# A change to a kernel

A Trainium2 kernel in raw Bass. Each change is traced through the code before it is run; then its result is given, and at the end why.

## The inputs

The reference program's inputs, by name, type and shape:

~~~text
L0_attn_a_x: float32 [2, 1024, 128]
L0_attn_a_Wq_w: float32 [128, 128]
L0_attn_a_Wq_b: float32 [128]
L0_attn_a_Wk_w: float32 [128, 128]
L0_attn_a_Wk_b: float32 [128]
L0_attn_a_Wv_w: float32 [128, 128]
L0_attn_a_Wv_b: float32 [128]
L0_attn_a_Wo_w: float32 [128, 128]
L0_attn_a_Wo_b: float32 [128]
L0_attn_b_norm_weight: float32 [128]
L0_attn_b_w_q: float32 [128, 128]
L0_attn_b_w_k: float32 [128, 128]
L0_attn_b_w_v: float32 [128, 128]
L0_attn_b_w_f: float32 [128, 128]
L0_attn_b_gnorm_weight: float32 [128]
L0_attn_b_w_o: float32 [128, 128]
L0_ffn_Wqkv: float32 [6, 128, 3072]
L0_ffn_q_scale: float32 [6, 64]
L0_ffn_k_scale: float32 [6, 64]
L0_ffn_Wo: float32 [6, 1024, 128]
L0_ffn_ln_g: float32 [6, 128]
L0_ffn_ln_b: float32 [6, 128]
L0_ffn_W1: float32 [6, 128, 682]
L0_ffn_b1: float32 [6, 682]
L0_ffn_W2: float32 [6, 341, 128]
L0_ffn_b2: float32 [6, 128]
~~~

## The kernel

This version passes the check below. Parts that the changes do not touch are left out, as marked.

~~~python
from contextlib import ExitStack
import concourse.bass as bass
from concourse import mybir
F32 = mybir.dt.float32
BF16 = mybir.dt.bfloat16
F32R = mybir.dt.float32r
ALU = mybir.AluOpType
ACT = mybir.ActivationFunctionType
AX = mybir.AxisListType
P = 128
B, T, D = 2, 1024, 128
N = B * T
CH = 512
NC = N // CH
LN_EPS = 1e-5
HA = 16
QB = T // P
DEPTH, HEADS, DH, WIN = 6, 16, 64, 32
INNER = HEADS * DH
PAIRS = HEADS // 2
BLK = 64
NB = CH // BLK
KEYS = BLK + WIN
QK_SCALE = 8.0
FI = int(D * 4 * 2 / 3)
FT = -(-FI // P)
FR = FI - (FT - 1) * P
HG, DG = 4, 32
KK = P // DG
KG = DG // KK
NEG = -1e30
SS_SCALE = 2.0 ** 16
SS_EPS = 1e-24 * SS_SCALE
SS_BACK = 8 * 0.6931471805599453
ONE = 1
def pipelined(eng, per, count, lag, slot, peel_last=False):
    def run(it, first=False, end=False):
        for j in range(lag if end else per):
            def unit(k, j=j):
                back, jj = divmod(j - k, per)
                if (first and back < 0) or (end and back >= 0):
                    return None
                return it + back, jj
            slot(j, unit)
    assert lag <= per
    run(0, first=True)
    with eng.Fori(1, count - 1 if peel_last else count) as it:
        run(it)
    if peel_last:
        run(count - 1)
    run(count, end=True)
def hybrid_kernel(nc, w, c, out):
    ctx = ExitStack()
    scope = [ctx]
    def sb(name, shape, dt=F32):
        return scope[0].enter_context(nc.sbuf_tensor(name, shape, dt))
    def sem(name):
        return ctx.enter_context(nc.semaphore(name))
    with ctx:
        bank = [ctx.enter_context(nc.psum_tensor(f"bank{i}", [P, CH], F32)) for i in range(4)]
        wide = [ctx.enter_context(nc.psum_tensor(f"wide{i}", [P, 2 * CH], F32)) for i in range(2)]
# ... lines 62 to 74 left out
        def cs(k):
            return slice(k * CH, (k + 1) * CH)
# ... lines 77 to 109 left out
        eps_set = sem("eps_set")
        with ExitStack() as inner:
            scope[0] = inner
            xtok = sb("xtok", [P, N // P, D])
            with nc.Block() as block:
                @block.sync
                def _(sp):
                    for n, (dst, src) in enumerate(((ident[:, :], c["ident"]), (identb[:, :], c["identb"]),
                                                    (jmean[:, :], c["jmean"]))):
                        sp.dma_start(dst, src).then_inc(const_ld, 16)
                    sp.dma_start(xtok[:, :, :], w["L0_attn_a_x"].rearrange("b (n p) d -> p (b n) d", p=P))\
                        .then_inc(x_ld, 16)
                @block.tensor
                def _(pe):
                    pe.wait_ge(const_ld, 48)
                    pe.wait_ge(x_ld, 16)
                    for k in range(NC):
                        for i in range(4):
                            m = pe.transpose(bank[k][:, i * P:(i + 1) * P], xtok[:, 4 * k + i, :], ident[:, :])
                        m.then_inc(tin_mm, 1)
                @block.scalar
                def _(act):
                    for k in range(NC):
                        act.wait_ge(tin_mm, k + 1)
                        act.activation(xT[:, cs(k)], bank[k][:, :], ACT.Copy).then_inc(tin_cp, 1)
                @block.vector
                def _(dve):
                    dve.memset(ln_eps[:, :], LN_EPS).then_inc(eps_set, 1)
                    dve.memset(ss_eps[:, :], SS_EPS).then_inc(eps_set, 1)
                    dve.memset(ss_back[:, :], SS_BACK).then_inc(eps_set, 1)
            scope[0] = ctx
        stage_a(nc, w, c, sem, bank, wide, xT, y, ident, identb, ln_pe, ln_act, ln_dve, cs, 0)
        S = stack_semaphores(sem)
# ... lines 143 to 147 left out
        out_mm, out_cp, out_st = sem("out_mm"), sem("out_cp"), sem("out_st")
        with ExitStack() as inner:
            scope[0] = inner
            otok = sb("otok", [P, N // P, D])
            with nc.Block() as block:
                @block.tensor
                def _(pe):
                    for k in range(NC):
                        for i in range(4):
                            m = pe.transpose(bank[k][:, i * P:(i + 1) * P],
                                             xT[:, (4 * k + i) * P:(4 * k + i + 1) * P], ident[:, :])
                        m.then_inc(out_mm, 1)
                @block.scalar
                def _(act):
                    for k in range(NC):
                        act.wait_ge(out_mm, k + 1)
                        act.activation(otok[:, 4 * k:4 * k + 4, :],
                                       bank[k][:, :].rearrange("p (i d) -> p i d", i=4), ACT.Copy).then_inc(out_cp, 1)
                @block.sync
                def _(sp):
                    ov = out.rearrange("b (n p) d -> p (b n) d", p=P)
                    for k in range(NC):
                        sp.wait_ge(out_cp, k + 1)
                        sp.dma_start(ov[:, 4 * k:4 * k + 4, :], otok[:, 4 * k:4 * k + 4, :]).then_inc(out_st, 16)
                    sp.wait_ge(out_st, 16 * NC)
            scope[0] = ctx
def stage_a(nc, w, c, sem, bank, wide, xT, y, ident, identb, ln_pe, ln_act, ln_dve, cs, ln_call):
    with ExitStack() as st:
        def sb(name, shape, dt=F32):
            return st.enter_context(nc.sbuf_tensor(name, shape, dt))
# ... lines 178 to 199 left out
        def hT(k):
            return y[:, cs(k)]
        with nc.Block() as block:
            @block.sync
            def _(sp):
                for i, nm in enumerate("qkvo"):
                    sp.dma_start(wtok[:, i, :], w[f"L0_attn_a_W{nm}_w"]).then_inc(a_ld, 16)
                    sp.dma_start(bias[:, i:i + 1], w[f"L0_attn_a_W{nm}_b"].rearrange("(p a) -> p a", a=1))\
                        .then_inc(a_ld, 16)
                for dst, src in ((hmask[:, :], c["a_hmask"]), (cmask[:, :, :], c["a_cmask"]), (dmask[:, :], c["a_dmask"])):
                    sp.dma_start(dst, src).then_inc(a_ld, 16)
            @block.tensor
            def _(pe):
                ln_pe(pe, ln_call, lambda k: xT[:, cs(k)])
                pe.wait_ge(a_ld, 16 * 11)
                pe.wait_ge(norm_done, 1)
                for i in range(4):
                    m = pe.transpose(bank[0][:, i * P:(i + 1) * P], wtok[:, i, :], ident[:, :])
                m.then_inc(wt_mm, 1)
                pe.wait_ge(wt_cp, 1)
                for k in range(NC):
                    for i in range(3):
                        n = 3 * k + i
                        o = bank[1 + n % 6] if n % 6 > 2 else bank[1 + n % 6][:, :]
                        if n >= 6:
                            pe.wait_ge(pr_cp, n - 5)
                        if i < 2:
                            m = pe.matmul(o, wT[:, i, :], hT(k), start=True, stop=True)
                        else:
                            for t in range(4):
                                m = pe.matmul(o[:, t * P:(t + 1) * P], y[:, (4 * k + t) * P:(4 * k + t + 1) * P],
                                              wT[:, 2, :], start=(t == 0), stop=(t == 3), skip_group_check=True)
                        m.then_inc(pr_mm, 1)
            @block.scalar
            def _(act):
                ln_act(act, ln_call)
                act.wait_ge(wt_mm, 1)
                act.activation(wT[:, :, :], bank[0][:, :].rearrange("p (i d) -> p i d", i=4), ACT.Copy).then_inc(wt_cp, 1)
                for n in range(3 * NC):
                    k, i = divmod(n, 3)
                    src = bank[1 + n % 6] if n % 6 > 2 else bank[1 + n % 6][:, :]
                    act.wait_ge(pr_mm, n + 1)
                    if i < 2:
                        act.activation((qT, kT)[i][:, cs(k)], src, ACT.Identity, bias=bias[:, i:i + 1]).then_inc(pr_cp, 1)
                    else:
                        act.activation(v[:, 4 * k:4 * k + 4, :], src.rearrange("p (t d) -> p t d", t=4), ACT.Copy)\
                            .then_inc(pr_cp, 1)
            @block.vector
            def _(dve):
                dve.memset(zero[:, :], 0.0).then_inc(zero_set, 1)
                ln_dve(dve, ln_call, lambda k: xT[:, cs(k)], hT)
                dve.drain().then_inc(norm_done, 1)
        s_mm, smax_done, exp_done = sem("a_s_mm"), sem("a_smax_done"), sem("a_exp_done")
# ... lines 253 to 259 left out
        LAG = 2
        SC, PR = 2, 4
# ... lines 262 to 266 left out
        def grp(a, n, g, i):
            return n + 1 if a == 0 else 4 * g + i - 3
        with nc.Block() as block:
            @block.tensor
            def _(pe):
                for b in range(B):
                    if b:
                        pe.wait_ge(o_cp, 2 * b)
                        pe.wait_ge(res_done, 2 * b)
                    for a in range(2):
                        pe.matmul(oacc[a][:, :], zero[:, 0:P], zero[:, :], start=True, stop=False, skip_group_check=True)
                    def slot(j, unit, b=b):
                        u = unit(0)
                        if u:
                            n, g, i = at(b, u)
                            s = scores[i % SC]
                            if i == 0:
                                pe.wait_ge(qm_done, g + 1)
                            pe.wait_ge(exp_done, n + 1)
                            for a in range((i + 4) // 4):
                                e = min(CH * (a + 1), P * (i + 1))
                                pe.matmul(s[:, CH * a:e], qm[:, i * P:(i + 1) * P], kT[:, b * T + CH * a:b * T + e],
                                          start=True, stop=False, skip_group_check=True)
                            pe.matmul(s[:, i * P:(i + 1) * P], identb[:, :], dmask[:, :],
                                      start=False, stop=True, skip_group_check=True).then_inc(s_mm, 1)
                        u = unit(LAG)
                        if u:
                            n, g, i = at(b, u)
                            if i == 0:
                                pe.wait_ge(vm_done, g + 1)
                            pe.wait_ge(pn_done, n + 1)
                            for a in range((i + 4) // 4):
                                pe.wait_ge(pt_cp[a], grp(a, n, g, i) - 1)
                                for kb in range(4 * a, min(4 * a + 4, i + 1)):
                                    m = pe.transpose(turned[a][:, (kb % 4) * P:(kb % 4 + 1) * P],
                                                     prob[:, i % PR, kb * P:(kb + 1) * P], ident[:, :])
                                m.then_inc(t_mm[a], 1)
                            for kb in range(i + 1):
                                if kb % 4 == 0:
                                    pe.wait_ge(pt_cp[kb // 4], grp(kb // 4, n, g, i))
                                m = pe.matmul(oacc[i // 4][:, (i % 4) * P:(i % 4 + 1) * P], vm[:, kb, :],
                                              pT[:, i % 2, kb, :], start=False, stop=False, skip_group_check=True)
                            m.then_inc(pv_mm, 1)
                    pipelined(pe, QB, HA, LAG, slot)
                    for a in range(2):
                        pe.wait_ge(o_cp, 2 * b + a + 1)
                        pe.matmul(scores[0][:, a * CH:(a + 1) * CH], wT[:, 3, :], oT[:, a * CH:(a + 1) * CH],
                                  start=True, stop=True).then_inc(wo_mm, 1)
            @block.scalar
            def _(act):
                act.sem_inc(exp_done, SC)
                for b in range(B):
                    def slot(j, unit, b=b):
                        u = unit(0)
                        if u:
                            n, g, i = at(b, u)
                            act.wait_ge(smax_done, n + 1)
                            act.wait_ge(pv_mm, n + 1)
                            e = P * (i + 1)
                            act.activation(prob[:, i % PR, 0:e], scores[i % SC][:, 0:e], ACT.Exp, bias=nmax[:, i % 4:i % 4 + 1],
                                           accum_out=rsum[:, i % 4:i % 4 + 1]).then_inc(exp_done, 1)
                        u = unit(LAG)
                        if u:
                            n, g, i = at(b, u)
                            act.wait_ge(pv_mm, n + 1 + PR - 2)
                            for a in range((i + 4) // 4):
                                k = min(4, i + 1 - 4 * a)
                                act.wait_ge(t_mm[a], grp(a, n, g, i))
                                act.activation(pT[:, i % 2, 4 * a:4 * a + k, :],
                                               turned[a][:, 0:k * P].rearrange("p (k q) -> p k q", k=k), ACT.Copy)\
                                    .then_inc(pt_cp[a], 1)
                    pipelined(act, QB, HA, LAG, slot)
                    act.wait_ge(pv_mm, units * (b + 1) + PR)
                    if b:
                        act.wait_ge(wo_mm, 2 * b)
                    for a in range(2):
                        act.activation(oT[:, a * CH:(a + 1) * CH], oacc[a][:, :], ACT.Identity, bias=bias[:, 2:3])\
                            .then_inc(o_cp, 1)
            @block.gpsimd
            def _(pool):
                pool.sem_inc(pv_mm, PR)
                for b in range(B):
                    with pool.Fori(0, HA) as h:
                        pool.wait_ge(pv_mm, units * b + QB * h + PR)
                        pool.tensor_tensor(vm[:, :, :], v[:, QB * b:QB * b + QB, :],
                                           cmask[:, bass.ds(h, 1), :].broadcast_to([P, QB, D]), ALU.mult).then_inc(vm_done, 1)
            @block.vector
            def _(dve):
                for b in range(B):
                    def slot(j, unit, b=b):
                        u = unit(0)
                        if u:
                            n, g, i = at(b, u)
                            if i == 0:
                                dve.wait_ge(s_mm, n)
                                dve.tensor_scalar(qm[:, :], qT[:, b * T:(b + 1) * T], hmask[:, bass.ds(u[0], 1)], None, ALU.mult)\
                                    .then_inc(qm_done, 1)
                            dve.wait_ge(s_mm, n + 1)
                            dve.wait_ge(exp_done, n + 1)
                            dve.tensor_reduce(nmax[:, i % 4:i % 4 + 1], scores[i % SC][:, 0:P * (i + 1)], AX.X, ALU.max,
                                              negate=True).then_inc(smax_done, 1)
                        u = unit(1)
                        if u:
                            n, g, i = at(b, u)
                            dve.wait_ge(exp_done, n + 1 + SC)
                            dve.reciprocal(rinv[:, i % 4:i % 4 + 1], rsum[:, i % 4:i % 4 + 1]).then_inc(rinv_done, 1)
                            dve.wait_ge(rinv_done, n + 1)
                            dve.tensor_scalar(prob[:, i % PR, 0:P * (i + 1)], prob[:, i % PR, 0:P * (i + 1)],
                                              rinv[:, i % 4:i % 4 + 1], None, ALU.mult).then_inc(pn_done, 1)
                    pipelined(dve, QB, HA, 1, slot)
                    for a in range(2):
                        dve.wait_ge(wo_mm, 2 * b + a + 1)
                        xs = xT[:, b * T + a * CH:b * T + (a + 1) * CH]
                        dve.scalar_tensor_tensor(out=xs, in0=scores[0][:, a * CH:(a + 1) * CH], scalar=bias[:, 3:4], in1=xs,
                                                 op0=ALU.add, op1=ALU.add).then_inc(res_done, 1)
def stack_semaphores(sem):
    names = """ld const_ld zeroed wst_ld wqkv_ready wo_ready ffw_ld q_mm k_mm ssq_mm ssk_mm va_mm vs_ld
            s_mm t_mm pv_mm wo_mm sqq_done sqk_done rlq_done rlk_done rq_done rk_done va_cp exp_done
            pt_cp o_cp pq_done pk_done swap_ld addq_done addk_done qn_done kn_done smax_done ssub_done
            ssum_done rinv_done pn_done y_add y_start shift_done a_mm g_mm gelu_done h_done out_mm y_done
            bias_done x_done"""
    return {n: sem("b_" + n) for n in names.split()}
def stack(rep, ln_call, S, nc, w, c, bank, wide, xT, y, ident, identb, ln_eps, ss_eps, ss_back,
          ln_pe, ln_act, ln_dve, norm_done, cs, cen):
    with ExitStack() as st:
        def sb(name, shape, dt=F32):
            return st.enter_context(nc.sbuf_tensor(f"b{rep}_{name}", shape, dt))
        PAD = BLK
        xs = sb("xs", [P, N])
        rot = sb("rot", [P, 4, T])
        band = sb("band", [P, 2, 4 * KEYS], BF16)
        same = sb("same", [P, P])
        wst = sb("wst", [P, 4, P])
        wqkv = sb("wqkv", [P, 3, P])
        wo = sb("wo", [P, P])
        qks = sb("qks", [P, 2])
        lng = sb("lng", [P, 2])
        w1 = sb("w1", [P, 2, FT * P])
        w2 = sb("w2", [P, FT, P])
        b1 = sb("b1", [P, 2, FT])
        b2 = sb("b2", [P, 1])
        sq = sb("sq", [P, 2, CH])
        rr = sb("rr", [P, 2, 2, CH])
        prc = sb("prc", [P, 2, 2, CH])
        prs = sb("prs", [P, 2, 2, CH])
        sws = sb("sws", [P, 2, 2, CH])
        qd = sb("qd", [P, 2, NB, 2, BLK])
        kr = sb("kr", [P, PAD + T])
        va = sb("va", [P, 1 + N // P, P])
        vs = sb("vs", [P, N // P, P])
        prob = sb("prob", [P, 4, NB, P])
        smx = sb("smx", [P, 2, NB])
        ssm = sb("ssm", [P, 2, NB])
        rinv = sb("rinv", [P, 2, NB])
        pT = sb("pT", [P, 2, 4, P])
        oT = sb("oT", [P, 2, NB, BLK])
        gel = sb("gel", [P, FT, CH])
        hid = sb("hid", [P, 2, FT, CH])
        L0 = DEPTH * rep
        U0 = 32 * L0
        def um(u, l):
            return 32 * l + 4 * u[0] + u[1], u[1]
        def at_bank(i):
            return bank[i] if i >= 4 else bank[i][:, :]
        with nc.Block() as block:
            @block.sync
            def _(sp):
                for dst, src in ((rot[:, :, :], c["rot"]), (band[:, :, :], c["band"]), (same[:, :], c["same_head"])):
                    sp.dma_start(dst, src).then_inc(S["const_ld"], 16)
                with sp.Fori(L0, L0 + DEPTH) as l:
                    li = l - L0
                    def pair_weights(p, sp=sp, l=l, li=li):
                        sp.wait_ge(S["wqkv_ready"], ONE + PAIRS * l + p)
                        sp.wait_ge(S["wo_ready"], ONE + PAIRS * l + p)
                        sp.wait_ge(S["zeroed"], ONE + 9 * (rep + 1))
                        wq = w["L0_ffn_Wqkv"][li, :, :].rearrange("d (i q f) -> d i q f", i=3, f=P)
                        sp.dma_start(wst[:, 0:3, :], wq[:, :, p, :]).then_inc(S["wst_ld"], 16)
                        sp.dma_start(wst[:, 3, :], w["L0_ffn_Wo"][li, bass.ts(p, P), :]).then_inc(S["wst_ld"], 16)
                    pair_weights(0)
                    sp.wait_ge(S["y_done"], ONE + NC * l)
                    sp.wait_ge(S["zeroed"], ONE + 9 * (rep + 1))
                    for i, nm in enumerate(("L0_ffn_q_scale", "L0_ffn_k_scale")):
                        for h in range(2):
                            sp.dma_start(qks[h * DH:(h + 1) * DH, i:i + 1], w[nm][li, :].rearrange("(p a) -> p a", a=1))\
                                .then_inc(S["ld"], 16)
                    f = "L0_ffn_"
                    for a in range(2):
                        sp.dma_start(w1[:, a, 0:FI], w[f + "W1"][li, :, a * FI:(a + 1) * FI]).then_inc(S["ffw_ld"], 16)
                        for i in range(FT):
                            r = P if i < FT - 1 else FR
                            sp.dma_start(b1[0:r, a, i:i + 1], w[f + "b1"][li, a * FI + i * P:a * FI + i * P + r]
                                         .rearrange("(p a) -> p a", a=1)).then_inc(S["ffw_ld"], 16)
                    sp.dma_start(w2[:, 0:FT - 1, :], w[f + "W2"][li, 0:(FT - 1) * P, :].rearrange("(i p) d -> p i d", p=P))\
                        .then_inc(S["ffw_ld"], 16)
                    sp.dma_start(w2[0:FR, FT - 1, :], w[f + "W2"][li, (FT - 1) * P:FI, :]).then_inc(S["ffw_ld"], 16)
                    for dst, nm in ((lng[:, 0:1], "ln_g"), (lng[:, 1:2], "ln_b"), (b2[:, 0:1], "b2")):
                        sp.dma_start(dst, w[f + nm][li, :].rearrange("(p a) -> p a", a=1)).then_inc(S["ffw_ld"], 16)
                    def slot(j, unit, sp=sp, l=l):
                        u = unit(0)
                        if u:
                            U, k = um(u, l)
                            sp.wait_ge(S["pk_done"], ONE + U + 1)
                            for h in range(4):
                                o = h ^ 1
                                sp.dma_start(sws[32 * o:32 * o + 32, k % 2, :, :], prs[32 * h:32 * h + 32, k % 2, :, :])\
                                    .then_inc(S["swap_ld"], 16)
                            sp.wait_ge(S["va_cp"], ONE + U + 1)
                            sp.dma_start(vs[0:BLK, 4 * k:4 * k + 4, :], va[BLK:P, 4 * k:4 * k + 4, :]).then_inc(S["vs_ld"], 16)
                            sp.dma_start(vs[BLK:P, 4 * k:4 * k + 4, :], va[0:BLK, 4 * k + 1:4 * k + 5, :]).then_inc(S["vs_ld"], 16)
                    for j in range(4):
                        slot(j, lambda k, j=j: (0, j))
                    with sp.Fori(1, PAIRS) as p:
                        pair_weights(p)
                        for j in range(4):
                            slot(j, lambda k, j=j: (p, j))
            @block.gpsimd
            def _(pool):
                if rep == 0:
                    for s in S.values():
                        pool.sem_inc(s, ONE)
                for t in (w1[:, :, :], w2[:, :, :], b1[:, :, :], qd[:, :, :, :, :], kr[:, 0:PAD], va[:, 0, :],
                          prob[:, :, :, 0:P - KEYS]):
                    pool.memset(t, 0.0).then_inc(S["zeroed"], 1)
                pool.wait_ge(S["zeroed"], ONE + 9 * rep + 7)
                for b in range(B):
                    pool.memset(xs[BLK:P, b * T:b * T + 1], 0.0).then_inc(S["zeroed"], 1)
                with pool.Fori(L0, L0 + DEPTH) as l:
                    def slot(j, unit, pool=pool, l=l):
                        u = unit(2)
                        if u:
                            U, k = um(u, l)
                            pool.wait_ge(S["rinv_done"], ONE + U + 1)
                            pool.tensor_tensor(prob[:, k, :, P - KEYS:P], prob[:, k, :, P - KEYS:P],
                                               rinv[:, k % 2, :].rearrange("p (b a) -> p b a", a=1).broadcast_to([P, NB, KEYS]),
                                               ALU.mult).then_inc(S["pn_done"], 1)
                        u = unit(0)
                        if u:
                            U, k = um(u, l)
                            pool.wait_ge(S["swap_ld"], ONE + 64 * (U + 1))
                            for i, nm in enumerate(("addq_done", "addk_done")):
                                pool.tensor_tensor(prc[:, k % 2, i, :], prc[:, k % 2, i, :], sws[:, k % 2, i, :], ALU.add)\
                                    .then_inc(S[nm], 1)
                    pipelined(pool, 4, PAIRS, 3, slot)
            @block.tensor
            def _(pe):
                pe.wait_ge(S["const_ld"], ONE + 48 * (rep + 1))
                ln_pe(pe, ln_call, lambda k: xT[:, cs(k)])
                with pe.Fori(L0, L0 + DEPTH) as l:
                    def slot(j, unit, pe=pe, l=l):
                        a, b, d = unit(0), unit(1), unit(3)
                        if a:
                            U, k = um(a, l)
                            X = xs[:, cs(k)]
                            if j == 0:
                                pe.wait_ge(S["wqkv_ready"], ONE + PAIRS * l + a[0] + 1)
                            pe.wait_ge(S["va_cp"], ONE + U)
                            pe.matmul(bank[0][:, :], wqkv[:, 0, :], X, start=True, stop=True).then_inc(S["q_mm"], 1)
                        if d:
                            UD, kd = um(d, l)
                            turn(pe, UD, kd, 0)
                        if a:
                            pe.wait_ge(S["pk_done"], ONE + U)
                            pe.matmul(bank[1][:, :], wqkv[:, 1, :], X, start=True, stop=True).then_inc(S["k_mm"], 1)
                        if d:
                            values(pe, UD, kd, 0)
                        if a:
                            pe.wait_ge(S["sqq_done"], ONE + U + 1)
                            pe.wait_ge(S["y_add"], ONE + UD if d else 32 * l)
                            pe.matmul(bank[2][:, :], same[:, :], sq[:, 0, :], start=True, stop=True).then_inc(S["ssq_mm"], 1)
                        if d:
                            turn(pe, UD, kd, 1)
                        if b:
                            UB, kb = um(b, l)
                            first = kb % 2 == 0
                            pe.wait_ge(S["kn_done"], ONE + UB + 1)
                            pe.wait_ge(S["ssub_done"], ONE + UB)
                            for h in range(2):
                                s = wide[0][:, h * CH:h * CH + 4 * KEYS]
                                pe.matmul(s, identb[:, :], band[:, 0 if first and h == 0 else 1, :],
                                          start=True, stop=False, skip_group_check=True)
                                for i in range(4):
                                    n = 4 * h + i
                                    at = PAD + (kb % 2) * CH + n * BLK - WIN
                                    m = pe.matmul(s[:, i * KEYS:(i + 1) * KEYS], qd[:, kb % 2, n, :, :]
                                                  .rearrange("p h q -> p (h q)"), kr[:, at:at + KEYS],
                                                  start=False, stop=(i == 3), skip_group_check=True)
                            m.then_inc(S["s_mm"], 1)
                        if d:
                            values(pe, UD, kd, 1)
                        if a:
                            pe.wait_ge(S["sqk_done"], ONE + U + 1)
                            pe.wait_ge(S["rlk_done"], ONE + U)
                            pe.matmul(bank[3][:, :], same[:, :], sq[:, 1, :], start=True, stop=True).then_inc(S["ssk_mm"], 1)
                            pe.wait_ge(S["pq_done"], ONE + U + 1)
                            for t in range(4):
                                at = k * CH + t * P
                                m = pe.matmul(bank[0][:, t * P:(t + 1) * P], xs[:, at:at + P], wqkv[:, 2, :],
                                              start=(t == 0), stop=(t == 3), skip_group_check=True)
                            m.then_inc(S["va_mm"], 1)
                        if d:
                            if kd == 0:
                                pe.wait_ge(S["wo_ready"], ONE + PAIRS * l + d[0] + 1)
                            pe.wait_ge(S["o_cp"], ONE + 4 * UD + 4)
                            if a:
                                pe.wait_ge(S["rlq_done"], ONE + U + 1)
                            else:
                                pe.wait_ge(S["rlq_done"], ONE + 32 * l + 32)
                                pe.wait_ge(S["y_add"], ONE + UD)
                            pe.matmul(bank[2][:, :], wo[:, :], oT[:, kd % 2, :, :].rearrange("p b q -> p (b q)"),
                                      start=True, stop=True).then_inc(S["wo_mm"], 1)
                    def turn(pe, UD, kd, h):
                        if h == 0:
                            pe.wait_ge(S["pn_done"], ONE + UD + 1)
                        pe.wait_ge(S["pt_cp"], ONE + 2 * UD + h)
                        for i in range(4):
                            m = pe.transpose(bank[6][:, i * P:(i + 1) * P], prob[:, kd, 4 * h + i, :], ident[:, :])
                        m.then_inc(S["t_mm"], 1)
                    def values(pe, UD, kd, h):
                        pe.wait_ge(S["pt_cp"], ONE + 2 * UD + h + 1)
                        pe.wait_ge(S["o_cp"], ONE + 4 * UD + 2 * h)
                        if h == 0:
                            pe.wait_ge(S["vs_ld"], ONE + 32 * (UD + 1))
                        for i in range(4):
                            n = 4 * h + i
                            v = va[:, 1 + 4 * kd + n // 2, :] if n % 2 else vs[:, 4 * kd + n // 2, :]
                            m = pe.matmul(bank[7][:, i * P:(i + 1) * P], v, pT[:, h, i, :],
                                          start=(i == 0), stop=(i == 3), skip_group_check=True)
                        m.then_inc(S["pv_mm"], 1)
                    pe.wait_ge(S["shift_done"], ONE + 4 * l + 2)
                    pipelined(pe, 4, PAIRS, 3, slot)
                    pe.wait_ge(S["shift_done"], ONE + 4 * l + 4)
                    for name, count in (("va_cp", 32), ("pk_done", 32), ("y_add", 32), ("rlk_done", 32),
                                        ("ssub_done", 32), ("pt_cp", 64), ("o_cp", 128)):
                        pe.wait_ge(S[name], ONE + count * (l + 1))
                    ln_pe(pe, ln_call + 1 + (l - L0), lambda k: xs[:, cs(k)])
                    pe.wait_ge(S["ffw_ld"], ONE + 208 * (l + 1))
                    def up(k, pe=pe, l=l):
                        pe.wait_ge(S["bias_done"], ONE + NC * l + k + 1)
                        for i in range(FT):
                            if k:
                                pe.wait_ge(S["h_done"], ONE + FT * (NC * l + k - 1) + i + 1)
                            for a, nm in enumerate(("a_mm", "g_mm")):
                                pe.matmul(at_bank(2 * i + a), w1[:, a, i * P:(i + 1) * P], cen[:, k, :],
                                          start=True, stop=True).then_inc(S[nm], 1)
                    up(0)
                    for k in range(NC):
                        if k + 1 < NC:
                            up(k + 1)
                        pe.wait_ge(S["h_done"], ONE + FT * (NC * l + k + 1))
                        if k >= 2:
                            pe.wait_ge(S["y_done"], ONE + NC * l + k - 1)
                        for i in range(FT):
                            m = pe.matmul(bank[6 + k % 2], w2[:, i, :], hid[:, k % 2, i, :], start=(i == 0), stop=(i == FT - 1))
                        m.then_inc(S["out_mm"], 1)
            @block.scalar
            def _(act):
                ln_act(act, ln_call)
                with act.Fori(L0, L0 + DEPTH) as l:
                    act.preload_act_table_set("natural_log_exp_and_others")
                    def slot(j, unit, act=act, l=l):
                        a, b, d = unit(0), unit(1), unit(3)
                        def turned(h):
                            act.wait_ge(S["t_mm"], ONE + 2 * UD + h + 1)
                            act.activation(pT[:, h, :, :], bank[6].rearrange("p (i q) -> p i q", i=4), ACT.Copy)\
                                .then_inc(S["pt_cp"], 1)
                        def outputs(h):
                            act.wait_ge(S["pv_mm"], ONE + 2 * UD + h + 1)
                            o = bank[7].rearrange("p (i h q) -> p i h q", i=4, h=2)
                            for e in range(2):
                                act.activation(oT[e * DH:(e + 1) * DH, kd % 2, 4 * h:4 * h + 4, :],
                                               o[e * DH:(e + 1) * DH, :, e, :], ACT.Copy).then_inc(S["o_cp"], 1)
                        def inverse_norm(i, mm, ln, done):
                            act.wait_ge(S[mm], ONE + U + 1)
                            act.activation(rr[:, k % 2, i, :], bank[2 + i][:, :], ACT.Ln, bias=ss_eps[:, 0:1], scale=SS_SCALE)\
                                .then_inc(S[ln], 1)
                            act.wait_ge(S[ln], ONE + U + 1)
                            act.activation(rr[:, k % 2, i, :], rr[:, k % 2, i, :], ACT.Exp, bias=ss_back[:, 0:1], scale=-0.5)\
                                .then_inc(S[done], 1)
                        if a and j == 0:
                            g = PAIRS * l + a[0]
                            act.wait_ge(S["wst_ld"], ONE + 32 * (g + 1))
                            act.wait_ge(S["va_mm"], ONE + 4 * g)
                            act.activation(wqkv[:, :, :], wst[:, 0:3, :], ACT.Copy).then_inc(S["wqkv_ready"], 1)
                        if a and j == 3:
                            g = PAIRS * l + a[0]
                            act.wait_ge(S["wo_mm"], ONE + 4 * g)
                            act.activation(wo[:, :], wst[:, 3, :], ACT.Copy).then_inc(S["wo_ready"], 1)
                        if a:
                            U, k = um(a, l)
                            act.wait_ge(S["q_mm"], ONE + U + 1)
                            act.activation(sq[:, 0, :], bank[0][:, :], ACT.Square).then_inc(S["sqq_done"], 1)
                        if d:
                            UD, kd = um(d, l)
                            turned(0)
                        if a:
                            act.wait_ge(S["k_mm"], ONE + U + 1)
                            act.activation(sq[:, 1, :], bank[1][:, :], ACT.Square).then_inc(S["sqk_done"], 1)
                        if d:
                            outputs(0)
                        if a:
                            inverse_norm(0, "ssq_mm", "rlq_done", "rq_done")
                        if d:
                            turned(1)
                            outputs(1)
                        if b:
                            UB, kb = um(b, l)
                            act.wait_ge(S["ssub_done"], ONE + UB + 1)
                            act.activation(prob[:, kb, :, P - KEYS:P], prob[:, kb, :, P - KEYS:P], ACT.Exp, scale=QK_SCALE)\
                                .then_inc(S["exp_done"], 1)
                        if a:
                            inverse_norm(1, "ssk_mm", "rlk_done", "rk_done")
                            act.wait_ge(S["va_mm"], ONE + U + 1)
                            act.activation(va[:, 4 * k + 1:4 * k + 5, :], bank[0][:, :].rearrange("p (t d) -> p t d", t=4), ACT.Copy)\
                                .then_inc(S["va_cp"], 1)
                    pipelined(act, 4, PAIRS, 3, slot)
                    ln_act(act, ln_call + 1 + (l - L0))
                    for k in range(NC):
# ... lines 684 to 695 left out
            def _(dve):
                dve.wait_ge(S["zeroed"], ONE + 9 * (rep + 1))
                dve.wait_ge(S["const_ld"], ONE + 48 * (rep + 1))
                ln_dve(dve, ln_call, lambda k: xT[:, cs(k)], lambda k: y[:, cs(k)])
                dve.wait_ge(norm_done, NC * (ln_call + 1))
                def shift():
# ... lines 702 to 704 left out
                    dve.tensor_copy(dst[:, :, 1:T], src[:, :, 0:T - 1]).then_inc(S["shift_done"], 1)
                with dve.Fori(L0, L0 + DEPTH) as l:
                    dve.wait_ge(S["y_done"], ONE + NC * l)
                    shift()
                    dve.wait_ge(S["ld"], ONE + 64 * (l + 1))
                    def slot(j, unit, dve=dve, l=l):
                        a, b, c_, d = unit(0), unit(1), unit(2), unit(3)
                        if c_:
                            UC, kc = um(c_, l)
                            dve.wait_ge(S["exp_done"], ONE + UC + 1)
                            dve.tensor_reduce(ssm[:, kc % 2, :], prob[:, kc, :, P - KEYS:P], AX.X, ALU.add)\
                                .then_inc(S["ssum_done"], 1)
                            dve.wait_ge(S["ssum_done"], ONE + UC + 1)
                            dve.reciprocal(rinv[:, kc % 2, :], ssm[:, kc % 2, :]).then_inc(S["rinv_done"], 1)
                        if b:
                            UB, kb = um(b, l)
                            dve.wait_ge(S["addq_done"], ONE + UB + 1)
                            dve.wait_ge(S["rq_done"], ONE + UB + 1)
                            for h in range(2):
                                hs = slice(h * DH, (h + 1) * DH)
                                dve.tensor_tensor(qd[hs, kb % 2, :, h, :],
                                                  prc[hs, kb % 2, 0, :].rearrange("p (n q) -> p n q", n=NB),
                                                  rr[hs, kb % 2, 0, :].rearrange("p (n q) -> p n q", n=NB), ALU.mult)\
                                    .then_inc(S["qn_done"], 1)
                            dve.wait_ge(S["addk_done"], ONE + UB + 1)
                            dve.wait_ge(S["rk_done"], ONE + UB + 1)
                            at = PAD + (kb % 2) * CH
                            dve.tensor_tensor(kr[:, at:at + CH], prc[:, kb % 2, 1, :], rr[:, kb % 2, 1, :], ALU.mult)\
                                .then_inc(S["kn_done"], 1)
                        if a:
                            U, k = um(a, l)
                            t = slice((k % 2) * CH, (k % 2 + 1) * CH)
                            for i, sqd, done in ((0, "sqq_done", "pq_done"), (1, "sqk_done", "pk_done")):
                                dve.wait_ge(S[sqd], ONE + U + 1)
                                for o, r in ((prc, 0), (prs, 1)):
                                    m = dve.scalar_tensor_tensor(out=o[:, k % 2, i, :], in0=bank[i][:, :], scalar=qks[:, i:i + 1],
                                                                 in1=rot[:, 2 * i + r, t], op0=ALU.mult, op1=ALU.mult)
                                m.then_inc(S[done], 1)
                        if b:
                            sc = wide[0][:, :].rearrange("p (h c) -> p h c", h=2)[:, :, 0:4 * KEYS]\
                                .rearrange("p h (i k) -> p h i k", k=KEYS)
                            dve.wait_ge(S["s_mm"], ONE + UB + 1)
                            dve.tensor_reduce(smx[:, kb % 2, :], sc, AX.X, ALU.max).then_inc(S["smax_done"], 1)
                            dve.wait_ge(S["smax_done"], ONE + UB + 1)
                            dve.tensor_tensor(prob[:, kb, :, P - KEYS:P].rearrange("p (h i) k -> p h i k", h=2), sc,
                                              smx[:, kb % 2, :].rearrange("p (h i a) -> p h i a", h=2, a=1)
                                              .broadcast_to([P, 2, 4, KEYS]), ALU.subtract).then_inc(S["ssub_done"], 1)
                        if d:
                            UD, kd = um(d, l)
                            dve.wait_ge(S["wo_mm"], ONE + UD + 1)
                            dve.tensor_tensor(y[:, cs(kd)], bank[2][:, :], y[:, cs(kd)], ALU.add).then_inc(S["y_add"], 1)
                    pipelined(dve, 4, PAIRS, 3, slot)
                    dve.wait_ge(S["y_add"], ONE + 32 * (l + 1))
                    shift()
                    dve.wait_ge(S["shift_done"], ONE + 4 * l + 4)
                    dve.wait_ge(S["ffw_ld"], ONE + 208 * (l + 1))
                    ln_dve(dve, ln_call + 1 + (l - L0), lambda k: xs[:, cs(k)],
                           lambda k: cen[:, k, :], gain=lng[:, 0:1])
                    def hidden(k, dve=dve, l=l):
                        for i in range(FT):
# ... lines 765 to 781 left out
def stage_c(nc, w, c, sem, bank, wide, xT, y, ident, jmean, ln_eps, sqr, rstd, ln_pe, ln_act, ln_dve, norm_done, cs, ln_call):
    with ExitStack() as st:
        def sb(name, shape, dt=F32):
            return st.enter_context(nc.sbuf_tensor("c_" + name, shape, dt))
# ... lines 786 to 832 left out
        def rms_dve(dve, n, t):
            for k in range(NC):
                dve.wait_ge(rrs_done, NC * n + k + 1)
                dve.scalar_tensor_tensor(out=t(k), in0=t(k), scalar=gains[:, n:n + 1], in1=rstd[:, k, :],
                                         op0=ALU.mult, op1=ALU.mult).then_inc(rms_done, 1)
        with nc.Block() as block:
            @block.sync
            def _(sp):
                for i, nm in enumerate(names):
                    sp.dma_start(wtok[:, i, :], w["L0_attn_b_" + nm]).then_inc(ld, 16)
                for i, nm in enumerate(("norm_weight", "gnorm_weight")):
                    sp.dma_start(gains[:, i:i + 1], w["L0_attn_b_" + nm].rearrange("(p a) -> p a", a=1)).then_inc(ld, 16)
                for dst, nm in ((hmask[:, :], "c_hmask"), (pick[:, :, :], "c_pick"), (put[:, :, :], "c_put"),
                                (spread[:, :], "c_spread")):
                    sp.dma_start(dst, c[nm]).then_inc(ld, 16)
            @block.tensor
            def _(pe):
                ln_pe(pe, ln_call, lambda k: xT[:, cs(k)])
                rms_pe(pe, 0)
                pe.wait_ge(ld, 16 * 11)
                for i in range(5):
                    o = bank[i // 4]
                    m = pe.transpose(o[:, (i % 4) * P:(i % 4 + 1) * P], wtok[:, i, :], ident[:, :])
                m.then_inc(wt_mm, 1)
                pe.wait_ge(wt_cp, 2)
                pe.wait_ge(rms_done, NC)
                for k in range(NC):
                    for i in range(4):
                        if k:
                            pe.wait_ge(pr_cp, 4 * (k - 1) + i + 1)
                        pe.matmul(bank[i][:, :], wT[:, i, :], y[:, cs(k)], start=True, stop=True).then_inc(pr_mm, 1)
            @block.scalar
            def _(act):
                ln_act(act, ln_call)
                act.wait_ge(norm_done, NC * (ln_call + 1))
                rms_act(act, 0, lambda k: y[:, cs(k)])
                act.wait_ge(wt_mm, 1)
                act.activation(wT[:, 0:4, :], bank[0][:, :].rearrange("p (i d) -> p i d", i=4), ACT.Copy).then_inc(wt_cp, 1)
                act.activation(wT[:, 4, :], bank[1][:, 0:P], ACT.Copy).then_inc(wt_cp, 1)
                for k in range(NC):
                    for i in range(4):
                        act.wait_ge(pr_mm, 4 * k + i + 1)
                        if i < 3:
                            act.activation(qkv[:, i, cs(k)], bank[i][:, :], ACT.Silu).then_inc(pr_cp, 1)
                        else:
                            act.activation(f[:, cs(k)], bank[i][:, :], ACT.Copy).then_inc(pr_cp, 1)
                act.wait_ge(pr_cp, 4 * NC)
                act.activation(e[:, :], f[:, :], ACT.Abs).then_inc(f_step, 1)
                act.wait_ge(f_step, 1)
                act.activation(e[:, :], e[:, :], ACT.Exp, scale=-1.0).then_inc(f_step, 1)
                act.wait_ge(f_step, 2)
                act.activation(e[:, :], e[:, :], ACT.Ln, bias=1.0).then_inc(f_step, 1)
                act.wait_ge(f_step, 4)
                act.activation(e[:, :], f[:, :], ACT.Tanh, scale=-1.0 / 32).then_inc(f_step, 1)
            @block.vector
            def _(dve):
                ln_dve(dve, ln_call, lambda k: xT[:, cs(k)], lambda k: y[:, cs(k)])
                dve.wait_ge(norm_done, NC * (ln_call + 1))
                dve.wait_ge(ld, 16 * 11)
                rms_dve(dve, 0, lambda k: y[:, cs(k)])
                dve.memset(oT[:, :], 0.0)
                dve.tensor_copy(pickr[:, :, :], pick[:, :, :])
                dve.wait_ge(f_step, 3)
                dve.scalar_tensor_tensor(out=f[:, :], in0=f[:, :], scalar=0.0, in1=e[:, :], op0=ALU.min,
                                         op1=ALU.subtract).then_inc(f_step, 1)
                dve.wait_ge(f_step, 5)
                dve.tensor_scalar(f[:, :], e[:, :], 1.0, None, ALU.add).then_inc(f_step, 1)
                dve.wait_ge(f_step, 6)
                dve.reciprocal(f[:, :], f[:, :]).then_inc(f_step, 1)
                dve.wait_ge(f_step, 7)
                dve.scalar_tensor_tensor(out=s[:, :], in0=e[:, :], scalar=2.0, in1=f[:, :], op0=ALU.mult,
                                         op1=ALU.mult).then_inc(f_step, 1)
# ... lines 905 to 910 left out
        R = 2 * KG
        with nc.Block() as block:
            @block.gpsimd
            def _(pool):
                for t in (in_done, prod_done, acc_done, in_mm, scan_done):
                    pool.sem_inc(t, ONE)
                with pool.Fori(0, B) as b:
                    with pool.Fori(0, HG) as h:
                        g = b * HG + h
                        for i in range(3):
                            pool.wait_ge(hi_done, 3 * g + i + 1)
                            pool.tensor_tensor(lo[:, i, :], own[:, i, :], hi[:, i, :], ALU.subtract).then_inc(lo_done, 1)
            @block.tensor
            def _(pe):
                with pe.Fori(0, B) as b:
                    with pe.Fori(0, HG) as h:
                        g = b * HG + h
                        pe.wait_ge(own_done, 4 * g + 4)
                        pe.wait_ge(hi_done, 3 * g + 3)
                        pe.wait_ge(lo_done, 3 * g + 3)
                        pe.wait_ge(acc_done, ONE + 2 * g)
                        for a in range(2):
                            pe.matmul(bank[2 + a][:, :], spread[:, :], own[:, 3, cs(a)], start=True, stop=True).then_inc(rep_mm, 1)
                        def enter(r, pe=pe, g=g):
                            pe.wait_ge(in_done, ONE + R * g + r)
                            for a in range(2):
                                for part in (hi, lo):
                                    m = pe.matmul(bank[4 + a], pickr[:, r % KG, :], part[:, 1 if r < KG else 2, cs(a)],
                                                  start=(part is hi), stop=(part is lo))
                            m.then_inc(in_mm, 1)
                        def query(r, pe=pe, g=g):
                            pe.wait_ge(prod_done, ONE + R * g + r)
                            for a in range(2):
                                for part in (hi, lo):
                                    m = pe.matmul(bank[6 + a], pickr[:, r, :], part[:, 0, cs(a)],
                                                  start=(part is hi), stop=(part is lo))
                            m.then_inc(qb_mm, 1)
                        def gather(r, pe=pe, g=g):
                            pe.wait_ge(prod_done, ONE + R * g + r + 1)
                            for a in range(2):
                                m = pe.matmul(bank[a][:, :], spread[:, :] if r < KG else put[:, r % KG, :], prod[:, r % 2, cs(a)],
                                              start=(r % KG == 0), stop=(r % KG == KG - 1), skip_group_check=True)
                            m.then_inc(red_mm, 1)
                        enter(0)
                        query(0)
                        for r in range(KG):
                            enter(r + 1)
                            if r + 1 < KG:
                                query(r + 1)
                            gather(r)
                        pe.wait_ge(z_cp, 2 * g + 2)
                        pe.wait_ge(rep_cp, 4 * g + 4)
                        for i in range(QB):
                            m = pe.transpose(bank[2 + i // 4][:, (i % 4) * P:(i % 4 + 1) * P], zs[:, i * P:(i + 1) * P], ident[:, :])
                        m.then_inc(zt_mm, 1)
                        pe.wait_ge(p_step, 6 * g + 6)
                        for i in range(QB):
                            m = pe.transpose(bank[2 + i // 4][:, (i % 4) * P:(i % 4 + 1) * P],
                                             prr[:, i, :, :].rearrange("p k m -> p (k m)"), ident[:, :])
                        m.then_inc(pt_mm, 1)
                        for r in range(KG, R):
                            if r + 1 < R:
                                enter(r + 1)
                            gather(r)
            @block.scalar
            def _(act):
                act.sem_inc(red_mm, 2)
                with act.Fori(0, B) as b:
                    with act.Fori(0, HG) as h:
                        g = b * HG + h
                        act.wait_ge(in_mm, ONE + R * g)
                        for i in range(4):
                            src = qkv[:, i, bass.ds(b * T, T)] if i < 3 else s[:, bass.ds(b * T, T)]
                            act.activation(own[:, i, :], src, ACT.Copy, scale=hmask[:, bass.ds(h, 1)]).then_inc(own_done, 1)
                        for i in range(3):
                            act.wait_ge(own_done, 4 * g + i + 1)
                            act.activation(hi[:, i, :], own[:, i, :], ACT.Copy).then_inc(hi_done, 1)
                        act.wait_ge(scan_done, ONE + R * g)
                        for a in range(2):
                            act.wait_ge(rep_mm, 2 * g + a + 1)
                            act.activation(srep[:, cs(a)], bank[2 + a][:, :], ACT.Copy).then_inc(rep_cp, 1)
                            act.activation(lrep[:, cs(a)], bank[2 + a][:, :], ACT.Identity, bias=1.0, scale=-1.0).then_inc(rep_cp, 1)
                        act.wait_ge(red_mm, R * g + KG + 2)
                        for a in range(2):
                            act.activation(zs[:, cs(a)], bank[a][:, :], ACT.Copy).then_inc(z_cp, 1)
                        act.wait_ge(p_step, 6 * g + 2)
                        act.activation(pm[:, :, :], pm[:, :, :], ACT.Exp).then_inc(p_step, 1)
                        act.wait_ge(pt_mm, g + 1)
                        for a in range(2):
                            act.activation(prep[:, cs(a)], bank[2 + a][:, :], ACT.Copy).then_inc(prep_done, 1)
            @block.vector
            def _(dve):
                with dve.Fori(0, B) as b:
                    with dve.Fori(0, HG) as h:
                        g = b * HG + h
                        dve.wait_ge(rep_cp, 4 * g + 4)
# ... lines 1007 to 1050 left out
        sw_done, o_mm, o_add = sem("c_sw_done"), sem("c_o_mm"), sem("c_o_add")
        with nc.Block() as block:
            @block.scalar
            def _(act):
                for k in range(NC):
                    act.activation(oT[:, cs(k)], oT[:, cs(k)], ACT.Silu).then_inc(sw_done, 1)
                act.wait_ge(sw_done, NC)
                rms_act(act, 1, lambda k: oT[:, cs(k)])
            @block.tensor
            def _(pe):
                rms_pe(pe, 1)
                for k in range(NC):
                    pe.wait_ge(rms_done, NC + k + 1)
                    pe.matmul(bank[k][:, :], wT[:, 4, :], oT[:, cs(k)], start=True, stop=True).then_inc(o_mm, 1)
            @block.vector
            def _(dve):
                dve.wait_ge(sw_done, NC)
                rms_dve(dve, 1, lambda k: oT[:, cs(k)])
                for k in range(NC):
                    dve.wait_ge(o_mm, k + 1)
                    dve.tensor_tensor(xT[:, cs(k)], bank[k][:, :], xT[:, cs(k)], ALU.add).then_inc(o_add, 1)
# ... lines 1072 to 1107 left out
def kernel(**inputs):
# ... lines 1109 to 1114 left out
    for group, named in ((w, inputs), (c, constants())):
        for name, a in named.items():
            a = _np.ascontiguousarray(a)
            arrays[f"in_{name}"] = a
            group[name] = nc.dram_tensor(f"in_{name}", a.shape, _mybir.dt.from_np(a.dtype), kind="ExternalInput").ap()
    out = nc.dram_tensor("out_0", (B, T, D), _mybir.dt.float32, kind="ExternalOutput").ap()
# ... lines 1121 to 1124 left out
~~~

## The check

Each version is built for the chip and then run in the instruction-level simulator with its race detector on. The run must end, and the outputs must be finite and agree with the reference within bounds. A version can fail by a data race, a semaphore race, a deadlock, NaN or inf, wrong values, a read of memory that it has not written, or a refusal by the build. The simulator fills memory that was never written with NaN and refuses most reads of bytes that still belong to an earlier tile. The race detector takes semaphore waits and drains, with what follows from them, as order. Queue order serves between TensorE's matmuls and transposes, except in the row-tile case below; on another engine it does not order a compute instruction's write after an earlier compute instruction's read, whatever the distance. It also counts as data races, when nothing orders them, two engines on one PSUM bank and 32-partition quadrant, reads included; two matmuls from different row tiles of one tiling mode into one bank and quadrant; and two Pool instructions in which different Q7 cores both read or both write the same 16 partitions, the cores being counted from each operand's start partition. A wait on an engine's compute instruction covers its earlier compute instructions. Most reads of SBUF or PSUM bytes last written under another tensor's name are refused, padding included.

## Change 1, to the kernel above

~~~diff
--- before.py
+++ after.py
@@ -464,21 +464,21 @@
                     def slot(j, unit, sp=sp, l=l):
                         u = unit(0)
                         if u:
+                            if j == 0 and not isinstance(u[0], int):
+                                pair_weights(u[0])
                             U, k = um(u, l)
                             sp.wait_ge(S["pk_done"], ONE + U + 1)
                             for h in range(4):
                                 o = h ^ 1
                                 sp.dma_start(sws[32 * o:32 * o + 32, k % 2, :, :], prs[32 * h:32 * h + 32, k % 2, :, :])\
                                     .then_inc(S["swap_ld"], 16)
+                        u = unit(1)
+                        if u:
+                            U, k = um(u, l)
                             sp.wait_ge(S["va_cp"], ONE + U + 1)
                             sp.dma_start(vs[0:BLK, 4 * k:4 * k + 4, :], va[BLK:P, 4 * k:4 * k + 4, :]).then_inc(S["vs_ld"], 16)
                             sp.dma_start(vs[BLK:P, 4 * k:4 * k + 4, :], va[0:BLK, 4 * k + 1:4 * k + 5, :]).then_inc(S["vs_ld"], 16)
-                    for j in range(4):
-                        slot(j, lambda k, j=j: (0, j))
-                    with sp.Fori(1, PAIRS) as p:
-                        pair_weights(p)
-                        for j in range(4):
-                            slot(j, lambda k, j=j: (p, j))
+                    pipelined(sp, 4, PAIRS, 1, slot)
             @block.gpsimd
             def _(pool):
                 if rep == 0:
~~~

### Trace

1. The diff, by hunk. (a) SP's `slot` gains `pair_weights(u[0])` when `j == 0` and `u[0]` is not a Python int. This touches `wst`, `wst_ld`, and the waits on `wqkv_ready`, `wo_ready` and `zeroed`. (b) The `va_cp` wait and the two `vs` DMAs move under `unit(1)`, one slot later. This touches `va`, `vs` and `vs_ld`. (c) The hand-written pair 0 and the `Fori(1, PAIRS)` become `pipelined(sp, 4, PAIRS, 1, slot)`.

2. Run the driver by hand. `run(0, first=True)`: at j=0, unit(0)=(0,0) and unit(1) has back=-1, so None; at j=1, unit(1)=(0,0); at j=3, unit(1)=(0,2). In the loop, j=0 gives (it,0) and (it-1,3). The tail `run(8, end=True)` covers only j=0: unit(0) is None and unit(1)=(7,3). Every layer therefore gets 32 swaps and 32 `vs` pairs, in unit order.

3. Are the weights loaded exactly once per pair? In the first run `u[0]` is the int 0, so the slot skips it, and the untouched `pair_weights(0)` ahead of the `y_done` wait loads pair 0. In the loop `it + 0` is a register expression, so pairs 1 to 7 load. Per layer, `wst_ld` rises 8*32, matching `ONE + 32 * (g + 1)`. An expression as index is already used in `bass.ds(u[0], 1)` and `li`.

4. Could `wst` be overwritten too early, now that `va_cp` for unit 4p-1 no longer precedes it? ACT reads it in two copies, which raise `wqkv_ready` at j=0 and `wo_ready` at j=3. `pair_weights(p)` waits for both to reach ONE+8l+p, so both reads are complete. ACT passed the previous `wst_ld` threshold before those copies, so two pairs' increments never mix.

5. Swap DMA for U writes `sws[k % 2]`, last read by Pool at U-2. SP previously had `va_cp` >= ONE+U here and now has only ONE+U-1. The ordering has another source: `pk_done` ONE+U+1 comes from DVE in slot U, after `dve.wait_ge(S["addk_done"], ONE + UB + 1)` with UB=U-1. Both Pool adds through U-1 are therefore finished. At a layer's first unit, DVE's drain slots of the layer before have waited on the last adds.

6. `swap_ld`: can unit U+1's increments satisfy Pool's wait for U? Swap U+1 needs `pk_done` ONE+U+2, behind DVE's wait on `addq_done` for U, which Pool raised after `swap_ld` ONE+64(U+1). All four DMAs had landed. For `prs[k % 2]`, DVE rewrites at U+2 after the adds of U+1, later still.

7. `vs` write for U=4p+k against PE's read of U-4. The moved block keeps `va_cp` >= ONE+U+1. ACT raises that after `outputs(1)` of UD=U-3, which waits on `pv_mm` 2(U-3)+2, and PE's matmuls of U-4 precede that. The order survives the move.

8. `va` is now read later; does ACT overwrite it? ACT rewrites columns 4k+1..4k+4 at slot U+4. DMA U reads 4k..4k+4, and DMA U+1 also reads column 4k+4. PE's `values` for U+1 runs in slot U+4 behind `vs_ld` ONE+32(U+2), and ACT's `outputs(0)` waits for that `pv_mm` before the slot's `va` copy. Both reads are ordered first. Column 0 stays the memset zero.

9. `vs_ld` has several units in flight on one semaphore. The Trainium skill's DMA page warns that two in-flight DMAs sharing a semaphore can fill each other's count. Before the change, vs U+1 could already be issued before PE waited for U; the delay leaves the issuing queue, increment sequence and thresholds alike and puts no additional DMA in flight on that semaphore. A small uncertainty remains about how strictly the detector views it.

10. Deadlock? SP slot U waits for `pk_done` of U, which needs PE's k matmul in slot U; PE by then needs `vs_ld` only for U-4, issued in SP slot U-3. At slot 4p+4, `pair_weights(p+1)` needs `wo_ready` from ACT slot 4p+3, hence `wo_mm` up to unit 4p-1 (PE slot 4p+2), whose `vs` went out in SP slot 4p. Unit 4p+3's `vs` goes out in slot 4p+4, and PE wants it in slot 4p+6. The tail's (7,3) needs only `va_cp` ONE+32l+32, raised in ACT slot 31; PE uses it in drain slot 34. No cycle forms.

11. Lines left out (`hidden`, `shift`, `ln_*`) are not decisive. No shape, bank or allocation changes. The riskiest access is the earlier swap into `sws` without the newer `va_cp` wait, closed by DVE's `addk_done` wait ahead of `pk_done`. The later `va` read is closed by `vs_ld` and `pv_mm`. The forecast is a pass.

Verdict before the run: it passes the check (chance of passing: 93 in 100).

### Result

The version failed with a semaphore race.

~~~text
SemaphoreRace: PE (I-2177) waits for semaphore $146 b_vs_ld >= 33, which can be met by SP (I-1750) (incremented it to 17), SP (I-1751) (incremented it to 33) and also by SP (I-1760) (incremented it to 49), SP (I-1761) (incremented it to 65): on hardware the wait may pass after either.
~~~

## Trying a fix

PE's wait in `values` for U=0 wants `vs_ld` >= 33: ONE plus I-1750 and I-1751, unit 0's copies. I-1760 and I-1761 are unit 1's; no wait orders them after unit 0's landings or PE's wait. Formerly the queue ran vs U, swap U+1; PE had passed `kn_done` for U+1 in slot U+2, which follows Pool's wait on that swap and likely vouched for the earlier copies. Hunk (b) puts swap U+1 before vs U. Swap U+2 now follows it, and its `kn_done` comes after `values(pe, UD, kd, 0)` in slot U+3. Step 9 missed that. The repair can order unit U+1's increments after unit U's. SP waiting for `ONE + 32 * U` before unit U's copies does so in all layers and leaves PE's order alone.

~~~diff
--- before.py
+++ after.py
@@ -477,4 +477,5 @@
                             U, k = um(u, l)
                             sp.wait_ge(S["va_cp"], ONE + U + 1)
+                            sp.wait_ge(S["vs_ld"], ONE + 32 * U)
                             sp.dma_start(vs[0:BLK, 4 * k:4 * k + 4, :], va[BLK:P, 4 * k:4 * k + 4, :]).then_inc(S["vs_ld"], 16)
                             sp.dma_start(vs[BLK:P, 4 * k:4 * k + 4, :], va[0:BLK, 4 * k + 1:4 * k + 5, :]).then_inc(S["vs_ld"], 16)
~~~

At unit U exactly `ONE + 32 * U` has been requested, so SP's wait can be met only by earlier copies, and every later `vs_ld` increment follows them. PE's thresholds stay. For unit 0, Pool's initial ONE suffices. No deadlock arises, since issued copies need no later instruction. The main remaining risk is another order lost by swapping the queue positions; the traced `sws`, `va`, `vs` and `wst` accesses have waits of their own. Chance of passing: 87 in 100.

The patched version passed the check.

The pass bears out the missing order on `vs_ld`; the check does not show stale values on a chip, where the patched version was not run. The patch cures the fault: PE's wait for a unit can no longer be filled by the next unit's copies. It keeps all three hunks and gives up the overlap between two units' `vs` copies; SP may also be held there ahead of the next swaps.

## Why change 1 failed

The rule that decides the case is that, unless the waiting engine already knows the counted increments to have landed, an increment that a wait does not count and that could fill the count in their place must be ordered after that wait or after the increments it counts. The Trainium skill's DMA page gives the reason: another DMA's early engine completions can fill a shared count and leave stale reads. A chip could therefore be harmed; this kernel was not run on one.

Before the change, Pool's full `swap_ld` wait for the next unit gave the protection. It covered the `vs` copies that SP had issued ahead of that swap on the same queue. PE had that order through `kn_done` of the next unit before it reached `values`, so unit U's copies were known to have landed whichever increments filled the count.

The trace in hindsight. Step 9 went wrong. It named the right hazard, then closed it because the delay "leaves the issuing queue, increment sequence and thresholds alike and puts no additional DMA in flight". It took earlier overlap at issue to mean that nothing had protected PE's wait. Listing, for unit 0, which swap PE's chain had reached by slot 3 would have exposed the gap.

Step 5 noticed that the hunk drops a `va_cp` wait but never asked what the swap completions had implied for `vs`. Step 8 rests the later `va` read on the `vs_ld` wait, the very wait that races, so that argument was unsound in the failing version. Step 11 repeats it, and looks for the greatest risk at `sws` when it lay at the `vs_ld` wait. Its conclusion still held: before the `va` copy in slot U+4, ACT waits for `ssub_done` of U+3, which DVE raises after the adds that needed swap U+3, and SP issued `vs` U+1 before that swap. In the patched version the `vs_ld` wait is sound again. The recounts in steps 2, 3 and 10 hold.

To carry over. When DMAs sharing a semaphore move past other DMAs on the same issuing engine, check which later DMA's completion used to prove them landed before the consumer's wait. Check also whether the next DMAs on that semaphore can now start before such a proof.
